# A change to a kernel

A Trainium2 kernel in raw Bass. Each change is traced through the code before it is run; then its result is given, and at the end why.

## The inputs

From the reference program:

~~~python
kernel_name = 'mk_early_fusion_embed_d1_tok_img1024_r4_b71e93'
~~~

The reference program's inputs, by name, type and shape:

~~~text
x: float32 [64, 3, 64, 64]
x_txt: int32 [64, 128]
L0_tok_W: float32 [256, 768]
L0_txt_emb0: float32 [5000, 256]
L0_txt_emb1: float32 [5000, 64]
L0_txt_emb2: float32 [40000, 16]
L0_txt_emb3: float32 [217735, 4]
L0_txt_W0: float32 [256, 256]
L0_txt_W1: float32 [256, 64]
L0_txt_W2: float32 [256, 16]
L0_txt_W3: float32 [256, 4]
L0_attn_W_in: float32 [256, 256]
L0_attn_W_router: float32 [4, 256]
L0_attn_W_kv: float32 [256, 256]
L0_attn_W_beta: float32 [128, 256]
L0_attn_b_beta: float32 [4, 32]
L0_attn_W_q: float32 [32, 256]
L0_attn_W_out: float32 [256, 32]
L0_ffn_gate_w: float32 [8, 256]
L0_ffn_down_w: float32 [8, 64, 256]
L0_ffn_down_b: float32 [8, 64]
L0_ffn_up_w: float32 [8, 256, 64]
L0_ffn_up_b: float32 [8, 256]
~~~

## The kernel

This version passes the check below. Parts that the changes do not touch are left out, as marked.

~~~python
from contextlib import ExitStack
import concourse.bass as bass
from concourse import mybir
P = 128
ALU = mybir.AluOpType
ACT = mybir.ActivationFunctionType
AX = mybir.AxisListType
# ... lines 8 to 18 stand in the diff
    DK = D // P
    NS = w_out.shape[1 - 1] // 4
    NP = w_proj.shape[2]
    TG = GT // B
    NT = GT // P
    NG = T // TG
    TG_TXT = TXT_TILES // NT
    TILES = NG * NT
    NB = P // NS
    KO, VO, BO, QO = 0, P, 2 * P, 3 * P
    OPW = 3 * P + NS
    LO = OPW
    SLOTS = B // NB
    UA = 2 * NB
    XM = 4
    E = up_b.shape[0]
    C = w_down.shape[3]
    ROWS = [e.shape[0] for e in embs]
    WID = [e.shape[1] for e in embs]
    NE = len(embs)
    COL = [sum(WID[:i]) for i in range(NE + 1)]
    XW = COL[NE]
    LOW = [sum(ROWS[:i]) for i in range(NE)]
    XS = 4
# ... lines 43 to 48 stand in the diff
    route_d = nc.dram_tensor("route_dram", [NB, TILES, NB, 2, 2, SLOTS], F32).ap()
    gate_d = nc.dram_tensor("gate_dram", [B, T + 1, P], F32).ap()
    sq_d = nc.dram_tensor("sq_dram", [B, T + 1, P], F32).ap()
    topi = nc.dram_tensor("top_index_dram", [B, 2], U32).ap()
    with ExitStack() as whole:
        def sb(ctx, name, shape, dt=F32):
            return ctx.enter_context(nc.sbuf_tensor(name, shape, dt))
        def sem(name):
            return whole.enter_context(nc.semaphore(name))
        ps = whole.enter_context(nc.psum_tensor("ps", [P, 8, 512], F32))
        EARLY = IG * FK * GT
        held = sb(whole, "held", [P, EARLY + TILES * D])
        early = held[:, 0:EARLY]
        H = held[:, EARLY:EARLY + TILES * D].rearrange("p (k d) -> p k d", d=D)
        sm = sb(whole, "sm", [P, TILES, NB])
# ... lines 64 to 75 stand in the diff
        eps_t = sb(whole, "eps_t", [P, 1])
        wout_sb, wout_in = sb(whole, "wout_sb", [P, D]), sem("wout_in")
        sq = early[:, 0:2 * UNIT].rearrange("p (u j f) -> p u j f", u=2, j=NT)
        gate = sb(whole, "gate", [P, 2, NT, P])
        sq_in = [sem(f"sq_in{u}") for u in range(2)]
        def load_gated(sp, g, u):
            for tp in range(2):
                for dst, src in ((sq, sq_d), (gate, gate_d)):
                    sp.dma_start(dst[B * tp:B * tp + B, u],
# ... lines 85 to 93 stand in the diff
        KT = early[:, KT_AT:EARLY].rearrange("p (g n v t s) -> p g n v t s", v=2, g=5, n=NB, t=TG)
# ... lines 95 to 103 stand in the diff
                             keyT_d[g, :, :, ds(b * TG, TG)].rearrange("n j t s -> j n (t s)")).then_inc(ops_in[v], 16)
                sp.dma_start(KT[NS * g:NS * g + NS, NB, g, v].rearrange("p t s -> p (t s)"),
                             qT_d[g, :, ds(b * TG, TG)].rearrange("j t s -> j (t s)")).then_inc(ops_in[v], 16)
        def load_key_rows(sp, b, v, quadrants):
            for c in quadrants:
                for g in range(NB):
                    p0 = 32 * c + NB * g
                    sp.dma_start(KV[p0:p0 + NB, v, :, :, NS * g:NS * g + NS].rearrange("p t x f -> p (t x) f"),
                                 kvb_d[2 * g + c // 2, ds(b * TG, TG), :, KO:KO + P].rearrange(
                                     "t (x k) (n j) -> k n (t x) j", k=2, n=NB)[c % 2]).then_inc(ops_in[v], 16)
        def load_value_rows(sp, b, v):
            for k in range(2):
# ... lines 116 to 125 stand in the diff
            wtxt_sb = sb(ctx, "wtxt_sb", [P, 3, D])
            win_sb = sb(ctx, "win_sb", [P, DK, D])
            wproj_sb = sb(ctx, "wproj_sb", [P, DK, NP])
            bb_sb = sb(ctx, "bb_sb", [P, P])
            idx_sb = sb(ctx, "idx_sb", [P, TXT_TILES], I32)
            idx_f = sb(ctx, "idx_f", [P, TXT_TILES])
            below = sb(ctx, "below", [P, TXT_TILES])
            rel = sb(ctx, "rel", [P, NE, TXT_TILES], I32)
            rel_g = sb(ctx, "rel_g", [P, XS, NE, NT], I32)
            xcat = sb(ctx, "xcat", [P, XS, NT, XW])
            xcatT = sb(ctx, "xcatT", [P, NT, 3, P])
            stats = sb(ctx, "stats", [P, NT, 6])
            mv = sb(ctx, "mv", [P, NT, 2])
            std = sb(ctx, "std", [P, NT])
            rstd = sb(ctx, "rstd", [P, NT])
# ... lines 141 to 146 stand in the diff
            opb = sb(ctx, "opb", [P, 2, NT, OPW])
            kT = sb(ctx, "kT", [P, 2, NB, TG, SLOTS])
            qT = sb(ctx, "qT", [NS, 2, NB, TG, SLOTS])
            router_lg = sb(ctx, "router_lg", [P, TILES, NB])
            mx = sb(ctx, "mx", [P, TILES])
            ex, rank, cmp = (xcat[:, u].rearrange("p j w -> p (j w)")[:, 0:TILES * 4].rearrange("p (k n) -> p k n", n=4)
                             for u in range(3))
# ... lines 154 to 160 left out
            patch_in = [sem(f"patch_in{g}") for g in range(IG)]
            masks_step, masks_ready = sem("masks_step"), sem("masks_ready")
            idx_step, rel_ready = sem("idx_step"), sem("rel_ready")
            patch_h = sem("patch_h")
            xcat_clear, rel_staged = sem("xcat_clear"), sem("rel_staged")
            gathered = [sem(f"gathered{u}") for u in range(XS)]
            xcatT_ps, xcatT_ready = sem("xcatT_ps"), primed["xcatT_ready"]
            h_ps, h_ready = primed["h_ps"], sem("h_ready")
            stats_ready, mv_ready, std_ready, rstd_ready = (sem("stats_ready"), sem("mv_ready"),
                                                            sem("std_ready"), sem("rstd_ready"))
            xn_ready, xnT_ps, xnT_ready = sem("xn_ready"), primed["xnT_ps"], sem("xnT_ready")
            p1_ps, sg_ready, xpT_ready = primed["p1_ps"], sem("sg_ready"), primed["xpT_ready"]
            p2_ps, p2_read_act, kn_ready = primed["p2_ps"], primed["p2_read_act"], primed["kn_ready"]
            knorm_ready, knorm_step = sem("knorm_ready"), sem("knorm_step")
# ... lines 175 to 180 stand in the diff
            STORES = 16 * 2 * NT
            def store(sp, n, u):
                sp.wait_ge(kn_ready, n + 1 + PRIMED)
                sp.wait_ge(opb_ready, n + 1 + PRIMED)
                for j in range(NT):
                    for tp in range(2):
                        sp.dma_start(kvb_d[:, ds(n * TG + (2 * j + tp), 1)].rearrange("q o s f -> q (o s) f"),
                                     opb[B * tp:B * tp + B, u, j, 0:3 * P]).then_inc(opb_stored[u], 16)
            def store_columns(sp, n, u):
                sp.wait_ge(kqT_read, n + 1 + PRIMED)
                sp.dma_start(keyT_d[:, :, :, ds(n * TG, TG)].rearrange("g n j t s -> (n j) g (t s)"),
# ... lines 192 to 197 stand in the diff
                             kvb_d[:, ds(n * TG, TG), :, BO:BO + P].rearrange("q t s f -> q (t s) f")).then_inc(
                                 compacted, 16)
            with nc.Block() as block:
                @block.sync
                def _(sp):
                    sp.dma_start(idx_sb[:], idx).then_inc(idx_in, 16)
                    sp.dma_start(wtok_sb[:], wtok).then_inc(wtok_in, 16)
                    for g in range(IG):
# ... lines 206 to 209 left out
                    sp.dma_start(wproj_sb[:], w_proj).then_inc(weights_in, 16)
                    sp.dma_start(bb_sb[:], b_beta).then_inc(weights_in, 16)
                    sp.dma_start(consts_sb[:], consts).then_inc(consts_in, 16)
                    store(sp, 0, 0)
                    store_columns(sp, 0, 0)
                    with sp.Fori(0, NG // 2 - 1) as i:
                        for u in range(2):
# ... lines 217 to 222 stand in the diff
                    sp.wait_ge(kt_clear, 1)
                    sp.wait_ge(kqT_stored[0], 16 * NG + PRIMED)
                    load_key_columns(sp, 0, 0)
                @block.gpsimd
                def _(pool):
                    nc.gpsimd.memset(ident[:], 0.0).then_inc(masks_step, 1)
                    nc.gpsimd.memset(fold[:], 0.0).then_inc(masks_step, 1)
# ... lines 230 to 238 left out
                    def gather(n, u):
                        pool.wait_ge(xcat_clear, n + 1)
                        pool.wait_ge(rel_staged, n + 1)
                        pool.sem_inc(turns_pool, 1)
# ... lines 243 to 251 left out
                    pool.wait_ge(patch_h, IG)
                    nc.gpsimd.memset(KT, 0.0).then_inc(kt_clear, 1)
                @block.vector
                def _(dve):
# ... lines 256 to 259 left out
                    for t in range(NE):
# ... lines 261 to 263 left out
                        nc.vector.scalar_tensor_tensor(rel[:, t, :], idx_f[:], float(LOW[t]), below[:],
                                                       ALU.subtract, ALU.add).then_inc(rel_ready, 1)
# ... lines 266 to 268 left out
                    def stage_rows(n, u):
                        nc.vector.tensor_copy(rel_g[:, u], rel[:, :, ds(n * NT, NT)]).then_inc(rel_staged, 1)
                    for u in range(XS):
                        stage_rows(u, u)
                    nc.vector.memset(KV[:, 0], 0.0).then_inc(kv_clear, 1)
                    for u in range(1, XS):
                        clear_slot(u)
                    def norm_stats(n):
                        dve.wait_ge(h_ready, n + 1)
                        dve.wait_ge(xn_ready, n)
                        dve.sem_inc(turns_dve, 1)
                        for j in range(NT):
                            nc.vector.bn_stats(stats[:, j, :], H[:, ds(n * NT + j, 1), :].rearrange(
                                "p o d -> p (o d)")).then_inc(stats_ready, 1)
                        dve.wait_ge(stats_ready, n * NT + NT)
                        dve.sem_inc(turns_dve, 1)
# ... lines 285 to 287 left out
                    def norm_apply(n):
# ... lines 289 to 292 left out
                        for j in range(NT):
                            ins = nc.vector.tensor_scalar(
                                xn[:, j, :], H[:, ds(n * NT + j, 1), :].rearrange("p o d -> p (o d)"),
                                mv[:, j, 0:1], rstd[:, j:j + 1], ALU.subtract, ALU.mult)
                        ins.then_inc(xn_ready, 1)
                    def text_evacuate(n, j):
                        dve.wait_ge(xcatT_ps, n * NT + j + 1)
                        dve.wait_ge(h_ps, n + PRIMED)
                        nc.vector.tensor_copy(xcatT[:, j, 0:2, :], ps[:, 2 + j % 2, 0:2 * P].rearrange(
# ... lines 302 to 307 stand in the diff
                            text_evacuate(n, 1)
                        if not last:
                            norm_stats(n + 1)
# ... lines 311 to 316 stand in the diff
                        if not last:
                            norm_apply(n + 1)
                        if again:
                            stage_rows(n + XS, u)
                            clear_slot(u)
                        dve.wait_ge(ksq_ready, n + 1)
                        nc.vector.tensor_reduce(
# ... lines 324 to 326 left out
                        dve.wait_ge(opb_ready, n + PRIMED)
                        nc.vector.tensor_tensor(
                            beta_in[:], P2_PS[:, :, BO:BO + P], bb_sb[:].unsqueeze(1).to_broadcast([P, NT, P]),
                            ALU.add).then_inc(beta_in_ready, 1)
                        nc.vector.tensor_copy(router_lg[:, ds(n * NT, NT), :], P2_PS[:, :, LO:LO + NB])
                        dve.wait_ge(knorm_ready, n + 1)
                        nc.vector.tensor_scalar(knorm[:], knorm[:], 1e-6, None, ALU.add).then_inc(knorm_step, 1)
                        dve.wait_ge(knorm_step, 2 * n + 1)
                        nc.vector.reciprocal(knorm[:], knorm[:]).then_inc(knorm_step, 1)
                        dve.wait_ge(knorm_step, 2 * n + 2)
                        nc.vector.scalar_tensor_tensor(
# ... lines 338 to 343 stand in the diff
                        for u in range(XS):
# ... lines 345 to 350 stand in the diff
                        act.wait_ge(mv_ready, n + 1)
                        nc.scalar.activation(std[:], mv[:, :, 1], ACT.Sqrt, bias=eps_t[:]).then_inc(std_ready, 1)
                    def turned(n):
                        act.wait_ge(xnT_ps, n + 1 + PRIMED)
                        act.wait_ge(p1_ps, n + PRIMED)
                        nc.scalar.activation(xnT, XNT_PS, ACT.Copy).then_inc(xnT_ready, 1)
                    def group(n, u, text, last):
# ... lines 358 to 366 left out
                        nc.scalar.activation(opb[:, u, :, VO:VO + P], P2_PS[:, :, VO:VO + P], ACT.Copy)
                        nc.scalar.activation(opb[:, u, :, QO:QO + NS], P2_PS[:, :, QO:QO + NS],
# ... lines 369 to 375 left out
                        nc.scalar.activation(opb[:, u, :, BO:BO + P], beta_in[:], ACT.Sigmoid).then_inc(opb_ready, 1)
                        if text:
                            act.wait_ge(h_ps, n + 1 + PRIMED)
                            nc.scalar.activation(H[:, ds((n + IG) * NT, NT), :], H_PS, ACT.Copy).then_inc(h_ready, 1)
# ... lines 380 to 387 left out
                    act.dma_start(qT_d[:, :, 0, :].rearrange("g j s -> (g j) s"),
                                  KV[:, 0, 0, 0, 0:SLOTS]).then_inc(zero_filled, 16)
                    for g in range(IG):
                        act.wait_ge(patch_h, g + 1)
# ... lines 392 to 402 left out
                    for n in range(TG_TXT, NG):
                        group(n, n % 2, False, n == NG - 1)
                @block.tensor
                def _(pe):
                    pe.wait_ge(wtok_in, 16)
                    for g in range(IG):
                        pe.wait_ge(patch_in[g], 16)
                        for j in range(NT):
                            for k in range(FK):
                                mm = nc.tensor.matmul(ps[:, 4 * g + j // 2, (j % 2) * D:(j % 2) * D + D],
                                                      patch_sb[:, g, k, j * P:(j + 1) * P], wtok_sb[:, k, :],
                                                      start=(k == 0), stop=(k == FK - 1))
                        mm.then_inc(patch_h, 1)
# ... lines 416 to 444 left out
                    def group(n, u, text, text_after, last):
# ... lines 446 to 453 left out
                        if text:
                            text_transpose(n, 2, u)
                            text_transpose(n, 3, u)
                            pe.wait_ge(h_ready, n + IG)
# ... lines 458 to 475 left out
                        for j in range(NT):
                            nc.tensor.transpose(ps[:, 4, j * P:(j + 1) * P], opb[:, u % 2, j, KO:KO + P], ident[:])
                            mm = nc.tensor.transpose(ps[0:NS, 5, j * P:(j + 1) * P], opb[:, u % 2, j, QO:QO + NS],
# ... lines 479 to 485 left out
                    for n in range(TG_TXT - XS, NG):
                        group(n, n % XS, n < TG_TXT, n + 1 < TG_TXT, n == NG - 1)
# ... lines 488 to 491 left out
            def store_route(eng, tp):
                for k in range(3):
                    for h in range(2):
                        eng.wait_ge(routeT_ready, 2 * k + h + 1)
                        eng.dma_start(
                            route_d[:, CT * k:CT * k + CT, :, tp, h].rearrange("g k n s -> (k n) g s"),
                            routeT[0:NB * CT, k, h, B * tp:B * tp + B].rearrange("p (g s) -> p g s", g=NB)
                        ).then_inc(route_out, 16)
            with nc.Block() as block:
                @block.sync
                def _(sp):
                    store(sp, NG - 1, 1)
# ... lines 504 to 509 stand in the diff
                    sp.wait_ge(kqT_stored[1], 16 * NG + PRIMED)
                    sp.wait_ge(route_out, 16 * 12)
                @block.gpsimd
                def _(pool):
                    pool.wait_ge(p2_ps, NG + PRIMED)
                    nc.gpsimd.memset(KV[:, 1], 0.0).then_inc(kv_clear, 1)
# ... lines 516 to 521 left out
                def _(dve):
# ... lines 523 to 530 left out
                    nc.vector.tensor_tensor(ex, router_lg[:], per_tile(mx[:]),
                                            ALU.subtract).then_inc(logits_centred, 1)
                    link(nc.vector.memset(rank, 0.0))
                    for m in range(3):
# ... lines 535 to 539 left out
                        link(nc.vector.scalar_tensor_tensor(rank[:, :, m], rank[:, :, m], float(3 - m), tot[:],
                                                            ALU.add, ALU.subtract))
# ... lines 542 to 559 left out
                def _(pe):
                    pe.wait_ge(route_ready, 1)
                    pe.wait_ge(consts_in, 16)
                    for k in range(3):
                        nc.tensor.matmul(
                            ps[0:NB * CT, k, 0:P], rank[:, CT * k:CT * k + CT, :].rearrange("p t n -> p (t n)"),
                            by_place, start=True, stop=True).then_inc(route_ps, 1)
        with scan:
            S = sb(scan, "S", [P, SLOTS * P])
            keep = sb(scan, "keep", [P, SLOTS * P])
            decayed = sb(scan, "decayed", [P, 2, UNIT])
            brep = sb(scan, "brep", [P, 2, 2, 2 * UNIT])
            route = sb(scan, "route", [P, 2, TG // 2, NB, 2, 2, SLOTS])
            delta = sb(scan, "delta", [P, XM, TG, P])
            seen = sb(scan, "seen", [P, NT, P])
# ... lines 575 to 581 stand in the diff
            scaled_ready, keep_ready = sem("scaled_ready"), sem("keep_ready")
            route_in = [sem(f"route_in{v}") for v in range(2)]
            brep_in = [sem(f"brep_in{q}") for q in range(2)]
            BODY = 2 * TG
            BODIES = T // BODY
            def at(a, X):
                u = 2 * X + (1 - a if X == 0 else a)
                return slice(u * UNIT, u * UNIT + UNIT)
            def of_half(X):
                return slice(2 * X * UNIT, 2 * X * UNIT + 2 * UNIT)
# ... lines 592 to 599 left out
            BETA = ps[:, 4, :]
            def new_half(X):
                return ps[:, 5 + X:7 + X, :].rearrange("p k f -> p (k f)")
            def load_brep(eng, k, q):
                for g in range(NB):
                    eng.dma_start(
                        brep[NS * g:NS * g + NS, q],
                        beta_d[2 * g + 1:2 * g + 2, ds(k * 2, 2)].rearrange("o t s f -> o t (s f)").to_broadcast(
                            [NS, 2, 2 * UNIT])).then_inc(brep_in[q], 16)
# ... lines 609 to 614 stand in the diff
                                route[NS * g:NS * g + NS, v].rearrange("p k n t h s -> p (k n t h s)"),
                                route_d[ds(g, 1), ds(b * (TG // 2), TG // 2)].rearrange(
                                    "g k n t h s -> g (k n t h s)").to_broadcast([NS, 2 * TG * NB * SLOTS])).then_inc(
                                        route_in[v], 16)
                    def flush(w, q, steps):
                        for c in range(4):
                            sp.dma_start(
                                sq_d[:, ds(w * 4, steps)].rearrange("(g a x k) t f -> a k g x (t f)", a=2, x=XM, k=2)[
# ... lines 623 to 625 left out
                    def load_seen(b):
# ... lines 627 to 630 left out
                        for tp in range(2):
                            sp.dma_start(seen[B * tp:B * tp + B],
                                         sq_d[:, ds(b * TG, TG), :].rearrange("b (j tp) f -> tp b j f", tp=2)[tp]
                                         ).then_inc(seen_in, 16)
                    def store_gate(b):
                        sp.wait_ge(seen_ready, b + 1)
                        for tp in range(2):
                            sp.dma_start(gate_d[:, ds(b * TG, TG), :].rearrange("b (j tp) f -> tp b j f", tp=2)[tp],
                                         seen[B * tp:B * tp + B]).then_inc(gate_out, 16)
                    def batch(b, v, first, last):
                        for p in range(4):
# ... lines 642 to 646 left out
                                flush(b * 2 + p // 2, p // 2, 4)
                            if p == 0 and not first:
                                load_seen(b - 1)
                            if p == 2 and not first:
                                store_gate(b - 1)
                            if p == 0:
                                sp.wait_ge(state_ready, b * 32 + 4)
# ... lines 654 to 659 stand in the diff
                                                 qT_d[g, :, T, :]).then_inc(ops_in[1 - v], 16)
                            elif p == 1:
                                load_key_rows(sp, b + 1, 1 - v, (3,))
# ... lines 663 to 668 stand in the diff
                        batch(v, v, v == 0, False)
                    with sp.Fori(1, BODIES - 1) as i:
                        for v in range(2):
                            batch(i * 2 + v, v, False, False)
                    batch(T // TG - 2, 0, False, False)
                    batch(T // TG - 1, 1, False, True)
                    load_seen(T // TG - 1)
# ... lines 676 to 684 left out
                def _(pool):
                    def step(t, r, X):
                        pool.wait_ge(state_ready, t * 4 + (2 * X + 2))
                        nc.gpsimd.tensor_tensor(
                            decayed[:, X], S[:, at(1, X)],
                            brep[:, (r // 2) % 2, r % 2, X * UNIT:(X + 1) * UNIT], ALU.mult).then_inc(decayed_ready, 1)
# ... lines 691 to 737 left out
                def _(pe):
# ... lines 739 to 745 left out
                                    ps[32 * c:32 * c + 32, X, m * P:(m + 1) * P],
                                    key_columns(r // TG, r % TG, s), S[:, f0:f0 + P], start=False,
                                    stop=(m == 1))
                        mm.then_inc(r_ps, 1)
                    def seed_value(r, X):
                        nc.tensor.matmul(R[X], spread_v, KV[:, r // TG, r % TG, 2 * X:2 * X + 2, :].rearrange(
                            "p m f -> p (m f)"), start=True, stop=False)
# ... lines 753 to 759 stand in the diff
                            arg_open[a], 1)
                    def outer(t, r, X):
                        pe.wait_ge(delta_ready, t * 2 + (X + 1))
                        pe.wait_ge(decay_a, t * 2 + (X + 1))
                        pe.wait_ge(seed_b, t * 2 + (X + 1))
                        for k in range(2):
                            for m in range(2):
                                for a in range(2):
                                    c = 2 * a + k
                                    u = 2 * m + k
                                    mm = nc.tensor.matmul(
                                        ARG[a][X][:, u * P:(u + 1) * P],
                                        KV[32 * c:32 * c + 16, r // TG, r % TG, 2 * X + m, :],
# ... lines 773 to 778 left out
                    def body(i, last):
                        for r in range(BODY):
# ... lines 781 to 783 left out
                            for X in range(2):
# ... lines 785 to 787 left out
                                if tail and X:
                                    pe.wait_ge(ops_in[0], (T // BODY) * OPS_PER_BATCH + 64)
                                retrieve(ty, ry, Y)
                                if not (tail and X):
                                    open_arg(1, Y)
                                if X == 0 and nxt % TG == 0 and not tail:
                                    v = nxt // TG
                                    pe.wait_ge(ops_in[v], (i + (1 if v == 0 else 0)) * OPS_PER_BATCH + OPS_PER_BATCH)
                                seed_value(nxt, X)
                                if not tail:
                                    spread_beta(i * BODY + (r + 1), nxt, X)
# ... lines 799 to 804 stand in the diff
                    for X in range(2):
                        seed_value(0, X)
                        open_arg(0, X)
                    retrieve(0, 0, 0)
                    open_arg(1, 0)
                    spread_beta(0, 0, 1)
                    for i in range(BODIES):
# ... lines 812 to 814 left out
                def _(dve):
                    def decay(t, X):
# ... lines 817 to 819 left out
                        nc.vector.tensor_tensor(ARG[0][X], BETA, S[:, at(0, X)], ALU.mult).then_inc(decay_a, 1)
                    def residual(t, r, X):
                        dve.wait_ge(r_ps, t * 2 + (X + 1))
                        nc.vector.tensor_tensor(
                            delta[:, 2 * X:2 * X + 2, r % TG, :], R[X].rearrange("p (m f) -> p m f", m=2),
                            mask.unsqueeze(1).to_broadcast([P, 2, P]), ALU.mult).then_inc(delta_ready, 1)
# ... lines 826 to 853 left out
                    nc.vector.memset(zero16[:], 0.0).then_inc(zero16_ready, 1)
                    dve.wait_ge(consts_in, 16)
# ... lines 856 to 862 left out
        after = whole.enter_context(ExitStack())
# ... lines 864 to 872 left out
        with ExitStack() as ctx:
            z = early[:, 4 * UNIT:6 * UNIT].rearrange("p (u j f) -> p u j f", u=2, j=NT)
            zT = early[:, 6 * UNIT:7 * UNIT].rearrange("p (j c) -> p j c", j=NT)
            xn = early[:, 7 * UNIT:11 * UNIT].rearrange("p (u j d) -> p u j d", u=2, j=NT)
# ... lines 877 to 885 left out
            z_step, z_ready = sem("z_step"), primed["z_ready"]
            stats2, mv2, std2, rstd2, xn2 = sem("stats2"), sem("mv2"), sem("std2"), sem("rstd2"), sem("xn2")
            shift_ready, xn2_act = sem("shift_ready"), sem("xn2_act")
            xt_ps, xt_read, pool_ps = primed["xt_ps"], primed["xt_read"], sem("pool_ps")
            def groups(eng, turn):
                for g in range(2):
                    turn(g, g, g == 0, False)
                with eng.Fori(1, NG // 2 - 1) as i:
                    for u in range(2):
                        turn(i * 2 + u, u, False, False)
                for u in range(2):
                    turn(NG - 2 + u, u, False, u == 1)
            with nc.Block() as block:
                @block.sync
                def _(sp):
# ... lines 901 to 907 left out
                    for dst, src in ((wd_sb, w_down), (wu_sb, w_up), (gw_sb, gate_w), (iota_sb, iota8),
                                     (upb_sb, up_b), (downb_sb, down_b)):
                        sp.dma_start(dst[:], src).then_inc(gate_in, 16)
                    sp.wait_ge(last_out, 16)
                    with sp.Fori(2, NG // 2) as i:
# ... lines 913 to 917 left out
                def _(pool):
                    def block_output(g, u):
# ... lines 920 to 926 left out
                        nc.gpsimd.tensor_tensor(
                            z[:, u].rearrange("p j (n i) -> p j n i", n=NB),
                            z[:, u].rearrange("p j (n i) -> p j n i", n=NB),
                            sm[:, ds(g * NT, NT), :].unsqueeze(3).to_broadcast([P, NT, NB, NS]),
# ... lines 931 to 933 left out
                    with pool.Fori(1, NG // 2) as i:
# ... lines 935 to 937 left out
                def _(act):
# ... lines 939 to 943 left out
                    def turned(g):
                        act.wait_ge(xt_ps, g + 1 + PRIMED)
                        for k in range(DK):
                            nc.scalar.activation(XT[:, k, :, ds(g * TG, TG)].rearrange("p b t -> p t b"),
                                                 ps[:, 6 + k, :].rearrange("p (t b) -> p t b", b=B),
                                                 ACT.Copy).then_inc(xt_read, 1)
                    def turn(g, u, first, last):
# ... lines 951 to 959 left out
                        for j in range(BY_ACT):
                            ins = nc.scalar.activation(
                                xn[:, u, j, :], H[:, ds(g * NT + j, 1), :].rearrange("p o d -> p (o d)"),
# ... lines 963 to 970 left out
                    turned(NG - 1)
                @block.vector
                def _(dve):
                    def turn(g, u, first, last):
                        hg = H[:, ds(g * NT, NT), :].rearrange("p (q k) d -> p q k d", k=2)
# ... lines 976 to 979 left out
                        dve.sem_inc(turns_dve, 1)
                        for j in range(NT):
                            ins = nc.vector.bn_stats(stats[:, j, :], H[:, ds(g * NT + j, 1), :].rearrange(
# ... lines 983 to 985 left out
                        dve.sem_inc(turns_dve, 1)
# ... lines 987 to 996 left out
                        for j in range(BY_ACT, NT):
                            ins = nc.vector.tensor_scalar(
                                xn[:, u, j, :], H[:, ds(g * NT + j, 1), :].rearrange("p o d -> p (o d)"),
                                mv[:, j, 0:1], rstd[:, j:j + 1], ALU.subtract, ALU.mult)
# ... lines 1001 to 1003 left out
                def _(pe):
# ... lines 1005 to 1046 left out
                    transposes(NG - 1, (NG - 1) % 2)
                    time_sum((NG - 1) % 2, False, True)
        with ExitStack() as ctx:
# ... lines 1050 to 1184 left out
            def experts(engine, b, n, k):
                _, values = nc.values_load_multi_w_load_instructions(
                    idx_row[:].rearrange("o (b k) -> o b k", k=2)[:, ds(b, n), k], engines=[engine],
                    min_val=0, max_val=E - 1)
                return values
            def down_operands(s, k, e):
                return wd_st[:, s, :, k, :], wd_sb[:, ds(e, 1), :, :].rearrange("p o k c -> p (o k) c")
            def column(a, b):
                return a[:, ds(b, 1)]
            def freed(b, row):
                return None if row is not None and row + LEAD < SL else b + (LEAD + 1 - SL)
            def up_operands(b, s, k, e):
                rows = slice(C * k, C * k + C)
                return (wu_st[rows, s, :], wu_sb[rows, ds(e, 1), :].rearrange("p o d -> p (o d)"),
                        twcol[rows, ds(b, 1)])
# ... lines 1200 to 1212 left out
            with nc.Block() as block:
                @block.gpsimd
                def _(pool):
                    def choose(b, n):
                        return list(experts(mybir.EngineType.Pool, b, n, 1))
                    def stage(b, s, e, before):
                        if before is not None:
                            pool.wait_ge(up_ps, before)
# ... lines 1221 to 1229 left out
                def _(dve):
                    def choose(b, n):
                        return list(experts(mybir.EngineType.DVE, b, n, 0))
                    def stage(b, s, e, before):
                        if before is not None:
                            dve.wait_ge(up_ps, before)
# ... lines 1236 to 1238 left out
                    def evacuate(b, s):
                        dve.wait_ge(up_ps, b + 1)
                        nc.vector.tensor_scalar(
                            XT[:, 1, ds(b, 1), :].rearrange("p o t -> p (o t)"), ps[:, 4 + 2 * (s % 2) + 1, 0:T],
# ... lines 1243 to 1253 left out
                def _(act):
# ... lines 1255 to 1258 left out
                    def evacuate(b, s):
                        act.wait_ge(up_ps, b + 1)
                        nc.scalar.activation(
                            XT[:, 0, ds(b, 1), :].rearrange("p o t -> p (o t)"), ps[:, 4 + 2 * (s % 2), 0:T],
# ... lines 1263 to 1280 left out
                def _(pe):
                    def down(b, s):
                        pe.wait_ge(wd_dve, b + 1)
                        pe.wait_ge(wd_act, b + 1)
                        for k in range(DK):
                            mm = nc.tensor.matmul(ps[:, s % 4, 0:T], wd_st[:, s, k].rearrange("p e c -> p (e c)"),
                                                  XT[:, k, ds(b, 1), :].rearrange("p o t -> p (o t)"),
# ... lines 1288 to 1305 left out
        staged, out_ps, sum_ready, stored = sem("staged"), sem("out_ps"), primed["sum_ready"], sem("stored")
        with nc.Block() as block:
            def stage_src(g, k):
                return XT[:, k, :, ds(g * TG, TG)].rearrange("p b t -> p t b")
# ... lines 1310 to 1312 left out
            def _(act):
# ... lines 1314 to 1320 left out
                with act.Fori(1, NG // 2) as i:
# ... lines 1322 to 1324 left out
            def _(pe):
# ... lines 1326 to 1337 left out
                with pe.Fori(1, NG // 2) as i:
# ... lines 1339 to 1341 left out
            def _(dve):
                with dve.Fori(0, NG // 2) as i:
                    for u in range(2):
                        g = i * 2 + u
                        hg = H[:, ds(g * NT, NT), :]
# ... lines 1347 to 1351 left out
            def _(sp):
                with sp.Fori(0, NG) as g:
                    sp.wait_ge(sum_ready, g + 1 + PRIMED)
                    for tp in range(2):
                        sp.dma_start(
                            out[:, ds(g * TG, TG), :].rearrange("b (j tp) d -> tp b j d", tp=2)[tp],
                            H[B * tp:B * tp + B, ds(g * NT, NT), :]).then_inc(stored, 16)
                sp.wait_ge(stored, 16 * 2 * NG)
def kernel(x, x_txt, L0_tok_W, L0_txt_emb0, L0_txt_emb1, L0_txt_emb2, L0_txt_emb3, L0_txt_W0, L0_txt_W1,
           L0_txt_W2, L0_txt_W3, L0_attn_W_in, L0_attn_W_router, L0_attn_W_kv, L0_attn_W_beta, L0_attn_b_beta,
           L0_attn_W_q, L0_attn_W_out, L0_ffn_gate_w, L0_ffn_down_w, L0_ffn_down_b, L0_ffn_up_w, L0_ffn_up_b):
    import numpy as np
    import concourse.bacc as bacc
    from concourse.bass_utils import run_bass_kernel_spmd
    A = np.asarray
    x, x_txt = A(x), A(x_txt)
    B, CI, IM, _ = x.shape
# ... lines 1369 to 1371 left out
    T = G * G + x_txt.shape[1]
    NB, NS = L0_attn_b_beta.shape
    E, C, _ = L0_ffn_down_w.shape
    def side_by_side(a, b):
        t = np.zeros((a.shape[0] + b.shape[0], a.shape[1] + b.shape[1]), np.float32)
        t[:a.shape[0], :a.shape[1]] = a
        t[a.shape[0]:, a.shape[1]:] = b
        return t
    def chunks(w):
        return w.reshape(-1, 128, w.shape[1]).transpose(1, 0, 2)
    feat = x.reshape(B, CI, G, PA, G, PA).transpose(1, 3, 5, 2, 4, 0).reshape(CI * PA * PA, G * G * B)
    feat = feat.reshape(-1, 128, (G * G) // 8, 8 * B).transpose(2, 1, 0, 3)
    kv = A(L0_attn_W_kv).reshape(NB, 2, NS, -1)
# ... lines 1385 to 1401 stand in the diff
        "wtok": chunks(A(L0_tok_W).T),
        "idx": x_txt.T.reshape(-1, 128).T,
        "emb0": side_by_side(A(L0_txt_emb0), A(L0_txt_emb1)), "emb1": side_by_side(A(L0_txt_emb2), A(L0_txt_emb3)),
        "wtxt": np.concatenate([A(w).T for w in (L0_txt_W0, L0_txt_W1, L0_txt_W2, L0_txt_W3)], 0),
        "w_in": chunks(A(L0_attn_W_in).T),
        "w_proj": chunks(proj),
        "b_beta": np.broadcast_to(A(L0_attn_b_beta).reshape(1, NB * NS), (128, NB * NS)),
        "w_out": np.concatenate([A(L0_attn_W_out).T] * 4, 0),
        "gate_w": chunks(A(L0_ffn_gate_w).T),
        "w_down": A(L0_ffn_down_w).transpose(2, 0, 1).reshape(D // 128, 128, E, C).transpose(1, 2, 0, 3),
        "w_up": np.concatenate([up, up], 0),
# ... lines 1413 to 1418 stand in the diff
    feed, aps = {}, {}
    for name, a in arrays.items():
        a = np.ascontiguousarray(a)
        feed[f"{name}_dram"] = a
        aps[name] = nc.dram_tensor(f"{name}_dram", a.shape, mybir.dt.from_np(a.dtype), kind="ExternalInput").ap()
    out = nc.dram_tensor("out_dram", (B, T, D), F32, kind="ExternalOutput").ap()
# ... lines 1425 to 1428 left out
~~~

## The check

Each version is built for the chip and then run in the instruction-level simulator with its race detector on. The run must end, and the outputs must be finite and agree with the reference within bounds. A version can fail by a data race, a semaphore race, a deadlock, NaN or inf, wrong values, a read of memory that it has not written, or a refusal by the build. The simulator fills memory that was never written with NaN and refuses most reads of bytes that still belong to an earlier tile.

## Change 1, to the kernel above

~~~diff
--- before.py
+++ after.py
@@ -8,11 +8,13 @@
 F32 = mybir.dt.float32
 I32 = mybir.dt.int32
 U32 = mybir.dt.uint32
+BF16 = mybir.dt.bfloat16
 ds = bass.ds
 EPS_LN = 1e-5
 PRIMED = 1
+PARTS_AHEAD = 128
 def early_fusion_kernel(nc, patches, wtok, idx, embs, wtxt, w_in, w_proj, b_beta, w_out,
-                        gate_w, w_down, w_up, up_b, down_b, iota8, consts, out):
+                        gate_w, w_down, w_up, up_b, down_b, iota8, consts, pick, out):
     IG, _, FK, GT = patches.shape
     TXT_TILES = idx.shape[1]
     B, T, D = out.shape
@@ -43,6 +45,7 @@
     XK = [(0, P), (P, P), (2 * P, XW - 2 * P)]
     UNIT = 4 * P
     kvb_d = nc.dram_tensor("kvb_dram", [UA, T, SLOTS // 2, 3 * P], F32).ap()
+    parts_d = nc.dram_tensor("parts_dram", [T, 3, B, P], BF16).ap()
     beta_d = nc.dram_tensor("beta_dram", [UA, T, SLOTS // 2, P], F32).ap()
     keyT_d = nc.dram_tensor("keyT_dram", [NB, NB, NS, T, SLOTS], F32).ap()
     qT_d = nc.dram_tensor("qT_dram", [NB, NS, T + 1, SLOTS], F32).ap()
@@ -64,12 +67,14 @@
         primed = {name: sem(name) for name in (
             "h_ps", "xnT_ps", "xcatT_ready", "p2_ps", "opb_ready", "p1_ps", "xpT_ready", "kss_ready",
             "p2_read_act", "kn_ready", "kqT_read", "tanh_ready", "xt_ps", "xt_read", "sum_ready", "z_ready",
-            "opb_stored0", "opb_stored1", "kqT_stored0", "kqT_stored1", "sq_out0", "sq_out1")}
+            "opb_stored0", "opb_stored1", "parts_stored0", "parts_stored1", "kqT_stored0", "kqT_stored1", "sq_out0", "sq_out1")}
         with nc.Block() as block:
             @block.sync
             def _(sp):
                 for s in primed.values():
                     sp.sem_inc(s, PRIMED)
+                for u in range(2):
+                    sp.sem_inc(primed[f"parts_stored{u}"], PARTS_AHEAD)
         turns_dve, turns_pool = sem("turns_dve"), sem("turns_pool")
         ident = sb(whole, "ident", [P, P])
         fold = sb(whole, "fold", [P, B])
@@ -85,9 +90,8 @@
                                  src[:, ds(g * TG + 1, TG), :].rearrange("b (j tp) f -> tp b j f", tp=2)[tp]
                                  ).then_inc(sq_in[u], 16)
         scan = whole.enter_context(ExitStack())
-        consts_sb, consts_in = sb(scan, "consts_sb", [P, 5, P]), sem("consts_in")
-        spread_v, spread_b, mask = consts_sb[:, 0, :], [consts_sb[:, 1 + X, :] for X in range(2)], consts_sb[:, 3, :]
-        by_place = consts_sb[:, 4, :]
+        consts_sb, consts_in = sb(scan, "consts_sb", [P, 3, P]), sem("consts_in")
+        spread_v, mask, by_place = (consts_sb[:, k, :] for k in range(3))
         KV = sb(scan, "KV", [P, 2, TG, XM, P])
         KT_COL = 2 * TG * SLOTS
         KT_AT = EARLY - 5 * NB * KT_COL
@@ -95,9 +99,11 @@
         def key_columns(v, t, s):
             at = KT_AT + (v * TG + t) * SLOTS + s
             return held[:, at:at + 31 * KT_COL + 1:KT_COL]
+        parts_stored = [primed[f"parts_stored{u}"] for u in range(2)]
         kv_clear, kt_clear, zero_filled = sem("kv_clear"), sem("kt_clear"), sem("zero_filled")
         ops_in = [sem(f"ops_in{v}") for v in range(2)]
-        OPS_PER_BATCH = 16 * 28
+        OPS_PER_BATCH = 16 * 27
+        PART_ROWS = TG * 3 * NB
         def load_key_columns(sp, b, v):
             for g in range(NB):
                 sp.dma_start(KT[NS * g:NS * g + NS, g, :, v].rearrange("p n t s -> p n (t s)"),
@@ -116,10 +122,6 @@
                 sp.dma_start(KV[16 + UA * k:16 + UA * k + UA, v].rearrange("p t x f -> p (t x) f"),
                              kvb_d[:, ds(b * TG, TG), :, VO:VO + P].rearrange("q t (x k) f -> k q (t x) f", k=2)[k]
                              ).then_inc(ops_in[v], 16)
-            for X in range(2):
-                sp.dma_start(KV[32 * X + 48:32 * X + 52, v].rearrange("p t x f -> p t (x f)"),
-                             beta_d[:, ds(b * TG, TG), 4 * X:4 * X + 4].rearrange(
-                                 "(g a) t s f -> a g t (s f)", a=2)[0]).then_inc(ops_in[v], 16)
         with ExitStack() as ctx:
             patch_sb = early.rearrange("p (g k t) -> p g k t", g=IG, k=FK)
             wtok_sb = sb(ctx, "wtok_sb", [P, FK, D])
@@ -141,6 +143,8 @@
             xn = KV[:, 1, 0:2].rearrange("p t x f -> p (t x f)").rearrange("p (j d) -> p j d", j=NT)
             xnT, sg, xpT = (KV[:, 1, 2 * k:2 * k + 2].rearrange("p k x f -> p k (x f)") for k in (1, 2, 3))
             beta_in = sb(ctx, "beta_in", [P, NT, P])
+            parts = wtok_sb[:].rearrange("p k d -> p (k d)").bitcast(BF16).rearrange(
+                "p (u j q f) -> p u j q f", u=2, j=NT, q=3)
             ksq = sb(ctx, "ksq", [P, NT, P])
             kss = sb(ctx, "kss", [P, NT, NB])
             knorm = sb(ctx, "knorm", [P, NT, NB])
@@ -175,6 +179,8 @@
             kqT_ps, kqT_read = sem("kqT_ps"), primed["kqT_read"]
             kqT_stored = [primed[f"kqT_stored{u}"] for u in range(2)]
             compacted = sem("compacted")
+            parts_step, parts_ready = sem("parts_step"), sem("parts_ready")
+            PARTS_STORES = 16 * 2 * NT
             ksq_ready, kss_ready, beta_in_ready = sem("ksq_ready"), primed["kss_ready"], sem("beta_in_ready")
             opb_ready = primed["opb_ready"]
             opb_stored = [primed[f"opb_stored{u}"] for u in range(2)]
@@ -192,6 +198,12 @@
                              kT[:, u].rearrange("p g t s -> p g (t s)")).then_inc(kqT_stored[u], 16)
                 sp.dma_start(qT_d[:, :, ds(n * TG + 1, TG)].rearrange("g j t s -> j g (t s)"),
                              qT[:, u].rearrange("p g t s -> p g (t s)")).then_inc(kqT_stored[u], 16)
+            def store_parts(sp, n, u):
+                sp.wait_ge(parts_ready, n + 2)
+                for j in range(NT):
+                    for tp in range(2):
+                        sp.dma_start(parts_d[ds(n * TG + (2 * j + tp), 1)].rearrange("o q b f -> b (o q) f"),
+                                     parts[B * tp:B * tp + B, u, j]).then_inc(parts_stored[u], 16)
             def compact(sp, n, u):
                 sp.wait_ge(opb_stored[u], (n - u) * (STORES // 2) + STORES + PRIMED)
                 sp.dma_start(beta_d[:, ds(n * TG, TG)].rearrange("q t s f -> q (t s) f"),
@@ -217,6 +229,8 @@
                             store(sp, i * 2 + (u + 1), 1 - u)
                             store_columns(sp, i * 2 + (u + 1), 1 - u)
                             compact(sp, i * 2 + u, u)
+                            store_parts(sp, i * 2 + u, u)
+                    store_parts(sp, NG - 2, 0)
                     sp.wait_ge(zero_filled, 16)
                     load_key_rows(sp, 0, 0, range(4))
                     load_value_rows(sp, 0, 0)
@@ -302,6 +316,18 @@
                             "p (k c) -> p k c", k=2))
                         nc.vector.tensor_copy(xcatT[0:XK[2][1], j, 2, :],
                                               ps[0:XK[2][1], 2 + j % 2, 2 * P:3 * P]).then_inc(xcatT_ready, 1)
+                    def split_beta(n, u, value):
+                        dve.wait_ge(opb_ready, n + 1 + PRIMED)
+                        dve.wait_ge(parts_stored[u], value)
+                        beta = opb[:, u, :, BO:BO + P]
+                        nc.vector.tensor_copy(parts[:, u, :, 0], beta).then_inc(parts_step, 1)
+                        dve.wait_ge(parts_step, n * 3 + 5)
+                        nc.vector.tensor_tensor(beta_in[:], beta, parts[:, u, :, 0], ALU.subtract).then_inc(parts_step, 1)
+                        dve.wait_ge(parts_step, n * 3 + 6)
+                        nc.vector.tensor_copy(parts[:, u, :, 1], beta_in[:]).then_inc(parts_step, 1)
+                        dve.wait_ge(parts_step, n * 3 + 7)
+                        nc.vector.tensor_tensor(parts[:, u, :, 2], beta_in[:], parts[:, u, :, 1],
+                                                ALU.subtract).then_inc(parts_ready, 1)
                     def group(n, u, text, again, last):
                         if text:
                             text_evacuate(n, 0)
@@ -311,6 +337,9 @@
                         if text:
                             text_evacuate(n, 2)
                             text_evacuate(n, 3)
+                        before = 1 - u % 2
+                        split_beta(n - 1, before,
+                                   n * (PARTS_STORES // 2) + (PARTS_AHEAD + PRIMED - (1 + before) * (PARTS_STORES // 2)))
                         dve.wait_ge(sg_ready, n + 1)
                         dve.wait_ge(p2_ps, n + PRIMED)
                         nc.vector.tensor_tensor(xpT, P1_PS, sg, ALU.mult).then_inc(xpT_ready, 1)
@@ -338,6 +367,9 @@
                             opb[:, u % 2, :, KO:KO + P].rearrange("p j (n i) -> p j n i", n=NB),
                             P2_PS[:, :, KO:KO + P].rearrange("p j (n i) -> p j n i", n=NB), -1.0,
                             knorm[:].unsqueeze(3).to_broadcast([P, NT, NB, NS]), ALU.mult, ALU.mult).then_inc(kn_ready, 1)
+                    dve.wait_ge(patch_h, IG)
+                    nc.vector.memset(opb[:, 1, :, BO:BO + P], 0.0).then_inc(parts_step, 1)
+                    dve.wait_ge(parts_step, 1)
                     norm_stats(0)
                     norm_apply(0)
                     with dve.Fori(0, TG_TXT // XS - 1) as i:
@@ -345,6 +377,7 @@
                             group(i * XS + u, u, True, True, False)
                     for n in range(TG_TXT - XS, NG):
                         group(n, n % XS, n < TG_TXT, False, n == NG - 1)
+                    split_beta(NG - 1, 1, (NG - 2) * (PARTS_STORES // 2) + PARTS_AHEAD + PRIMED)
                 @block.scalar
                 def _(act):
                     def norm_std(n):
@@ -504,6 +537,7 @@
                     store_columns(sp, NG - 1, 1)
                     compact(sp, NG - 2, 0)
                     compact(sp, NG - 1, 1)
+                    store_parts(sp, NG - 1, 1)
                     sp.dma_start(wout_sb[:], w_out).then_inc(wout_in, 16)
                     sp.wait_ge(compacted, 16 * NG)
                     store_route(sp, 0)
@@ -575,7 +609,10 @@
             seen_in, seen_step, seen_ready, gate_out = sem("seen_in"), sem("seen_step"), sem("seen_ready"), sem("gate_out")
             state_ready, r_ps, delta_ready, flushed = (sem("state_ready"), sem("r_ps"), sem("delta_ready"),
                                                        [primed[f"sq_out{q}"] for q in range(2)])
-            zero16, zero16_ready = sb(scan, "zero16", [P, UNIT], mybir.dt.bfloat16), sem("zero16_ready")
+            KB = sb(scan, "KB", [P, 2, SLOTS // 2 * P], BF16)
+            pick_sb, pick_in = sb(scan, "pick_sb", [P, TG * P // 2], I32), sem("pick_in")
+            pick_step = pick_sb[:].bitcast(BF16).rearrange("p (t f) -> p t f", t=TG)
+            zero16, zero16_ready = sb(scan, "zero16", [P, UNIT], BF16), sem("zero16_ready")
             arg_open = [sem(f"arg_open{a}") for a in range(2)]
             beta_ps, decay_a, seed_b, decayed_ready = sem("beta_ps"), sem("decay_a"), sem("seed_b"), sem("decayed_ready")
             round_ps, arg_ps, tanh_ready = sem("round_ps"), sem("arg_ps"), primed["tanh_ready"]
@@ -609,6 +646,11 @@
             with nc.Block() as block:
                 @block.sync
                 def _(sp):
+                    def load_beta_parts(b, v):
+                        sp.dma_start(
+                            KB[0:PART_ROWS, v],
+                            parts_d[ds(b * TG, TG)].rearrange("t q b f -> (t q) (b f)").rearrange(
+                                "r (g w) -> (r g) w", g=NB)[:, 0:SLOTS // 2 * P]).then_inc(ops_in[v], 16)
                     def load_route(b, v):
                         for g in range(NB):
                             sp.dma_start(
@@ -654,6 +696,7 @@
                                 if not last:
                                     load_key_rows(sp, b + 1, 1 - v, (0, 1, 2))
                                     load_value_rows(sp, b + 1, 1 - v)
+                                    load_beta_parts(b + 1, 1 - v)
                             if p == 1 and last:
                                 for g in range(NB):
                                     sp.dma_start(KT[NS * g:NS * g + NS, NB, g, 1 - v, 0, :],
@@ -663,6 +706,10 @@
                                 load_key_columns(sp, b + 1, 1 - v)
                             if p == 2 and not last:
                                 load_route(b + 1, 1 - v)
+                    sp.dma_start(pick_sb[:], pick).then_inc(pick_in, 16)
+                    for u in range(2):
+                        sp.wait_ge(parts_stored[u], PARTS_STORES * (NG // 2) + PARTS_AHEAD + PRIMED)
+                    load_beta_parts(0, 0)
                     load_route(0, 0)
                     sp.wait_ge(kv_clear, 2)
                     for v in range(2):
@@ -753,7 +800,7 @@
                     def spread_beta(t, r, X):
                         if not (isinstance(t, int) and t == 0 and X == 0):
                             pe.wait_ge(decay_a, t * 2 + X)
-                        nc.tensor.matmul(BETA, spread_b[X], KV[:, r // TG, r % TG].rearrange("p x f -> p (x f)"),
+                        nc.tensor.matmul(BETA, pick_step[0:PART_ROWS, r % TG], KB[0:PART_ROWS, r // TG, X * UNIT:X * UNIT + UNIT],
                                          start=True, stop=True).then_inc(beta_ps, 1)
                     def open_arg(a, X):
                         nc.tensor.matmul(ARG[a][X], zero16[:, 0:P], zero16[:], start=True, stop=False).then_inc(
@@ -799,6 +846,7 @@
                                     pe.wait_ge(tanh_ready, t * 4 + (2 * X + 2 + PRIMED))
                                     open_arg(0, X)
                     pe.wait_ge(consts_in, 16)
+                    pe.wait_ge(pick_in, 16)
                     pe.wait_ge(zero16_ready, 1)
                     pe.wait_ge(ops_in[0], OPS_PER_BATCH)
                     spread_beta(0, 0, 0)
@@ -1385,17 +1433,19 @@
     wb = A(L0_attn_W_beta).reshape(NB, NS, -1)
     proj = np.concatenate([kv[:, 0].reshape(NB * NS, -1), kv[:, 1].reshape(NB * NS, -1), wb.reshape(NB * NS, -1),
                            A(L0_attn_W_q), A(L0_attn_W_router)], 0).T
-    consts = np.zeros((128, 5, 128), np.float32)
+    consts = np.zeros((128, 3, 128), np.float32)
+    pick = np.zeros((128, 8, 128), np.uint16)
     for g in range(4):
         for k in range(4):
             consts[16 + 8 * (k % 2) + 2 * g + k // 2, 0, 32 * k + 4 * g:32 * k + 4 * g + 4] = 1.0
-            consts[32 * k + 4 * g:32 * k + 4 * g + 4, 3] = -np.kron(np.eye(4), np.ones(32))
-            consts[32 * k + 16 + g, 3] = 1.0
-        for X in range(2):
-            consts[32 * X + 48 + g, 1 + X, 32 * g:32 * g + 32] = 1.0
+            consts[32 * k + 4 * g:32 * k + 4 * g + 4, 1] = -np.kron(np.eye(4), np.ones(32))
+            consts[32 * k + 16 + g, 1] = 1.0
+        for t in range(8):
+            for q in range(3):
+                pick[12 * t + 4 * q + g, t, 32 * g:32 * g + 32] = 0x3F80
     for b in range(128):
         a, X = b // 8 % 2, b // 4 % 2
-        consts[b, 4, b // 16 * 16 + 8 * X + 4 * (a if X else 1 - a) + b % 4] = 1.0
+        consts[b, 2, b // 16 * 16 + 8 * X + 4 * (a if X else 1 - a) + b % 4] = 1.0
     up = A(L0_ffn_up_w).transpose(2, 0, 1)
     arrays = {
         "patches": feat,
@@ -1413,6 +1463,7 @@
         "up_b": A(L0_ffn_up_b),
         "down_b": A(L0_ffn_down_b),
         "consts": consts,
+        "pick": pick.reshape(128, -1).view(np.int32),
         "iota8": np.tile(np.arange(E, dtype=np.float32), (B, 1)),
     }
     nc = bacc.Bacc("TRN2", target_bir_lowering=False, num_devices=1)
~~~

### Trace

**Step 1. The hunks in order.**
- Header: `BF16`, `PARTS_AHEAD = 128`, a `pick` argument.
- `parts_d` [T, 3, B, P] bf16 in DRAM.
- `parts_stored0/1` join `primed`; each gets a further 128.
- `consts_sb` shrinks from 5 to 3 planes; `spread_b` goes.
- `OPS_PER_BATCH` 16*28 to 16*27; `PART_ROWS`.
- `load_value_rows` loses two beta DMAs into KV rows 48.. and 80...
- `parts` is a bf16 view of `wtok_sb`.
- `parts_step`, `parts_ready`, `PARTS_STORES`, `store_parts`.
- Sync: `store_parts` in the loop, then for NG-2, and for NG-1 in the second block.
- Vector: `split_beta`, its call per group, a memset of `opb[:, 1]` beta, a last call.
- Scan: `KB`, `pick_sb`, `load_beta_parts`, waits on `parts_stored`, a new operand pair in `spread_beta`, a `pick_in` wait.
- Host: `consts` with 3 planes, `pick`.

**Step 2. Shapes.** The halves `B*tp` for tp in 0..1 give B=64. `pick` has 8 steps, so TG=8 and GT=512, NT=4. NB=4, NS=32, SLOTS=16, UNIT=512. `ps[:, 4*g + j//2, (j%2)*D...]` fits D=256 and IG=2. `parts` needs 2*4*3*128 = 3072 bf16, or 1536 fp32, which is FK=6 with D=256. EARLY is then 6144 words, and KT_AT = 6144 - 20*256 = 1024, exactly past `sq`. The view fits, though FK itself is not printed.

**Step 3. Does the pick product give the old BETA?** Formerly row g, from `(g a)` at a=0, carried q=2g, slots 0..7, batches 16g..16g+7. Now `"(t q) (b f)"` has rows of 8192, split into g and w=2048, which is 16 batches, and `0:1024` keeps the first 8. Row index is 12t+4q+g; `pick[12 * t + 4 * q + g, t, 32 * g:32 * g + 32] = 0x3F80` matches. Rows 0..95 of both operands are loaded, and output is one bank of 512 fp32. Three bf16 pieces carry 24 bits, so values agree. Both operands are bf16 in SBUF at partition 0: legal.

**Step 4. Constants.** `spread_v, mask, by_place` are planes 0, 1, 2, and the host writes 0, 1, 2. `pick` is 128 x 1024 uint16 viewed as 512 int32 words, equal to `TG * P // 2`. The call that passes `pick` is in lines left out; nothing printed contradicts it.

**Step 5. ops_in.** Per batch: key rows 16, value rows 2, parts 1, key columns 8, total 27. For batch 0 the parts load comes in the scan block on `ops_in[0]`, again 27. The tail adds 4 DMAs of 16, matching `+ 64`. KV rows 48.. stay zero from the memsets, and `spread_v` weights them by zero. Closed by `OPS_PER_BATCH = 16 * 27`.

**Step 6. split_beta counters.** The memset makes `parts_step` 1. At group 0 the call has n=-1, before=1: waits are opb_ready>=1 (primed), `parts_stored[1]` >= 0+129-128 = 1, then parts_step 2, 3, 4; three increments, so the values match exactly. Group 1, n=0: 5, 6, 7. `parts_ready` becomes n+2 after split n, as `store_parts` waits. Slot reuse: split 0 waits 64+129-64 = 129, the initial value; split 2, in group 3, waits 192+129-64 = 257, one full store of 128 later; split 3 waits 256+129-128 = 257. The last, NG-1, waits 64*(NG-2)+129, which is all earlier odd stores. At each wait no later store of that slot has been issued, so partial counts cannot meet it.

**Step 7. Is opb or beta_in overwritten early?** ACT's sigmoid for n+1 needs `beta_in_ready`, which Vector raises after split n-1. `beta_in` is reused only after opb_ready shows sigmoid n-1 finished. Within the split each read after a write is separated by a `parts_step` wait. Split -1 reads the zeroed `opb[:, 1]`. Nothing is open here.

**Step 8. Deadlock?** Split m, in group m+1, needs `store_parts(m-2)`, which Sync issues after `store_columns(m-1)` and `compact(m-2)`. Those hang on group m-1's results only, so the printed waits form no cycle.

**Step 9. wtok_sb before reuse.** The patch matmuls read it; `dve.wait_ge(patch_h, IG)` precedes the first split. Closed.

**Step 10. KB slot reuse.** `load_beta_parts(b + 1, 1 - v)` follows `state_ready >= b*32+4`, the state entering step 8b. Reaching it required beta of step 8b-1 to be consumed through `decay_a`. Slot 1-v is free.

**Step 11. Who frees parts at the end of ctx?** `wtok_sb` is the first allocation in `ctx`, 6 KiB per partition. After `ctx` closes, `with scan:` first allocates `S`, 16*128 fp32 = 8 KiB. With stack-like reuse `S` lands on `parts`. The question is whether the DMAs that read `parts` have finished before `S` is written.

`store_parts(sp, NG - 2, 0)` is issued in the first block, `store_parts(sp, NG - 1, 1)` in the second. The second block then waits on `compacted`, `kqT_stored[1]` and `route_out`. `compacted` covers opb reads, because each compact waited on `opb_stored`; kqT_stored covers kT and qT. No line there waits on `parts_stored`. The first full wait, `sp.wait_ge(parts_stored[u], PARTS_STORES * (NG // 2) + ...)`, stands in the scan block on Sync only, after the pick DMA.

**Step 12. Does another edge close it?** The 12 route stores partly follow on Sync's queue, but the Trainium skill's DMA page says completion is not FIFO per issuing engine, so `route_out` says nothing about the parts stores. A barrier of engines at a block's end would not cover Sync's DMAs in flight; the explicit kqT and route waits are consistent with that.

**Step 13. Who first writes S?** Pool's step 0 waits `state_ready` >= 2X+2, so the initial state must contribute 4 before any step. That initialisation is in left-out lines of the scan block, untouched by the change, hence unable to wait on the new `parts_stored`. The shown neighbours on Vector wait only on `consts_in`, long met. The write to `S` is then unordered with the DMA read of `parts`.

**Step 14. Space.** Scan grows by KB 4 KiB and pick 2 KiB, less 1 KiB of consts. The total is not formed here.

**Step 15. Weighing.** Arithmetic, counts and slot rotation hold. The remaining fault is the storage of `parts` being reused by `S` while its last stores are ordered only against Sync. In time the DMA probably lands first, so values would likely be right; the race detector should object. Some doubt remains, as the initial write of `S` and the allocator's placement are not printed. The forecast is a data race.

Verdict before the run: it fails with a data race (chance of passing: 35 in 100).

### Result

The version passed the check. It also gave the right result on a Trainium2 chip.

## Why change 1 passed

A near version failed with a data race:

~~~text
RaceCondition: Single-core race (core 0)
READ(wtok_sb) without proper synchronization with prior op WRITE(wtok_sb) which is DVE instruction #45, but this READ is only synchronized with DVE instructions through #36.
Prior Instruction I-721 : DVE TensorCopy wait:S[parts_stored1]>=R[DVE_tmp_718] out=[dt.bfloat16@wtok_sb_set+1536:[[3072, 128], [384, 4], [1, 128]]] in=[dt.float32@opb_set+1920:[[3328, 128], [416, 4], [1, 128]]]  update:S[parts_step]++1
[cut]
~~~

From that version to this one:

~~~diff
--- before.py
+++ after.py
@@ -322,9 +322,9 @@
                         beta = opb[:, u, :, BO:BO + P]
                         nc.vector.tensor_copy(parts[:, u, :, 0], beta).then_inc(parts_step, 1)
-                        dve.wait_ge(parts_step, n * 3 + 4)
+                        dve.wait_ge(parts_step, n * 3 + 5)
                         nc.vector.tensor_tensor(beta_in[:], beta, parts[:, u, :, 0], ALU.subtract).then_inc(parts_step, 1)
-                        dve.wait_ge(parts_step, n * 3 + 5)
+                        dve.wait_ge(parts_step, n * 3 + 6)
                         nc.vector.tensor_copy(parts[:, u, :, 1], beta_in[:]).then_inc(parts_step, 1)
-                        dve.wait_ge(parts_step, n * 3 + 6)
+                        dve.wait_ge(parts_step, n * 3 + 7)
                         nc.vector.tensor_tensor(parts[:, u, :, 2], beta_in[:], parts[:, u, :, 1],
                                                 ALU.subtract).then_inc(parts_ready, 1)
~~~

The tightest place is the chain inside `split_beta`, where each Vector instruction reads what the one before it wrote. The VectorE page of the Trainium skill says the pipeline drain does not make a same-engine read after a write safe, so a wait or an explicit drain must order each pair.

The memset of `opb[:, 1, :, BO:BO + P]` raises `parts_step` to 1, and each split adds three. Before split n the count is therefore 3n+4, and its three increments reach 3n+5, 3n+6 and 3n+7. The passing version waits for exactly those: 2, 3, 4 for the split at n = -1 and 5, 6, 7 for n = 0.

The near version waited for `n * 3 + 4`, `+ 5` and `+ 6`, one lower each. At n = -1 the first wait asks for 1, which the memset had already given. The message shows a copy waiting on `parts_stored1`, writing `wtok_sb` at 1536 (slot 1 of `parts`) from `opb` at 1920 (slot 1, beta). The reader is likely the following `ALU.subtract` into `beta_in`, since its text is cut: it was synchronized only through #36, while the write was #45. The near version on a chip is not run.

The trace in hindsight. Steps 12, 13 and 15 went wrong. Step 11 says "With stack-like reuse `S` lands on `parts`", which the order of the allocations bears out, though no address of `S` is printed. Step 13 says the initialisation is "hence unable to wait on the new `parts_stored`". That treats unseen code as unordered, although the wait need not name that semaphore. An overlap and an unordered first write, the latter unproved, became the forecast. The result reports no such race, and the printed `sp.wait_ge(route_out, 16 * 12)`, which takes the full count of route stores that stand behind the parts stores on Sync's queue, is likely the order that excludes it.

Step 12 does not count `route_out` as covering the parts stores, although Sync's route stores follow them on the same queue and, like them, use all 16 SDMA engines; it also calls the `kqT_stored` and `route_out` waits consistent with blocks leaving Sync's DMAs in flight, which is weak support: the scan block reads those DRAM tensors back, so the waits have another purpose.

Step 6 had the deciding count: 2, 3, 4 after the memset's 1. Step 7 used it without stressing that one less would open the race. The recounted values of steps 5 and 6 hold. The message's row of 3072 elements agrees with step 2.

To carry over. When an added chain of Vector instructions waits on a shared counting semaphore, count every earlier increment, a start-up memset's included, and check that each wait equals the count after its own producer.
